# A change to a kernel

A Trainium2 kernel in raw Bass. Each change is traced through the code before it is run; then its result is given, and at the end why.

## The inputs

The reference program's inputs, by name, type and shape:

~~~text
x: float32 [12500, 64]
src: int32 [200000]
dst: int32 [200000]
edge_attr_64: float32 [200000, 64]
edge_type_8: int32 [200000]
edge_weight: float32 [200000]
node_type_4: int32 [12500]
L0_gnn_W1: float32 [64, 64]
L0_gnn_b1: float32 [64]
L0_gnn_W2: float32 [64, 64]
L0_gnn_b2: float32 [64]
L1_gnn_W1: float32 [64, 128]
L1_gnn_b1: float32 [128]
L1_gnn_W2: float32 [128, 64]
L1_gnn_b2: float32 [64]
L2_gnn_W0: float32 [64, 64]
L2_gnn_att0: float32 [1, 128]
L2_gnn_beta0: float32 [1]
L2_gnn_b0: float32 [64]
L2_gnn_W1: float32 [64, 64]
L2_gnn_att1: float32 [1, 128]
L2_gnn_beta1: float32 [1]
L2_gnn_b1: float32 [64]
L2_gnn_rW1: float32 [64, 64]
L2_gnn_rb1: float32 [64]
L2_gnn_rW2: float32 [64, 64]
L2_gnn_rb2: float32 [64]
L3_gnn_k_lin: float32 [4, 64, 64]
L3_gnn_q_lin: float32 [4, 64, 64]
L3_gnn_v_lin: float32 [4, 64, 64]
L3_gnn_a_lin: float32 [4, 64, 64]
L3_gnn_rel_att: float32 [8, 64, 64]
L3_gnn_rel_msg: float32 [8, 64, 64]
L3_gnn_rel_pri: float32 [8]
L3_gnn_skip: float32 [4]
~~~

## The kernel

This version passes the check below. Parts that the changes do not touch are left out, as marked.

~~~python
from contextlib import ExitStack
import concourse.bass as bass
from concourse import mybir
ALU = mybir.AluOpType
ACT = mybir.ActivationFunctionType
AX = mybir.AxisListType
F32 = mybir.dt.float32
BF16 = mybir.dt.bfloat16
I16 = mybir.dt.int16
I32 = mybir.dt.int32
U32 = mybir.dt.uint32
P = 128
C = 4
GE = P * C
# ... lines 15 to 21 stand in the diff
ND = -(-(N + P) // P) * P
# ... lines 23 to 29 stand in the diff
CHUNKS = N // CH
BIG = 2.0 ** 99
LN_EPS = 1e-5
SM_EPS = 1e-16
COS_EPS2 = 1e-16
SLOPE = 0.2
def build(nc, io, out):
    with ExitStack() as ctx:
# ... lines 38 to 49 left out
        def dram(name, shape, dt=F32):
            return nc.dram_tensor(name, shape, dt).ap()
        x1_d, x2_d, x3_d, h1_d, h2_d = (dram(f"{n}_d", (N, F)) for n in ("x1", "x2", "x3", "h1", "h2"))
        src_d = dram("src_d", (GROUPS + 1, P, C), I32)
        rel_d = dram("rel_d", (GROUPS + 1, P, C), I32)
# ... lines 55 to 61 stand in the diff
        stat_d = dram("stat_d", (ND, 3 * 4), BF16)
        stash_d = dram("stash_d", (GROUPS + 1, P, C * (F + 2)))
        reltab_d = dram("reltab_d", (NR * N, 2 * F))
        trash_d = dram("trash_d", (P, C * (F + 2)))
        acc = sb("acc", [P, ND])
        top = sb("top", [P, ND])
        iota16 = sb("iota16", [P, ND], I16)
# ... lines 69 to 72 left out
        ident = sb("ident", [P, P])
        work = sb("work", [P, 5440])
        rows = [sb(f"rows{k}", [P, C, 2 * F]) for k in range(RING)]
        pay = [sb(f"pay{k}", [P, C, F + 1]) for k in range(RING)]
        dwin = [sb(f"dwin{k}", [P, 3 * (F + 2)], BF16) for k in range(RING)]
        idx = [sb(f"idx{k}", [P, C], I32) for k in range(RING)]
        small = sb("small", [P, 256])
        wts = sb("wts", [P, 2400])
        bias = sb("bias", [P, 640])
        bank = [ctx.enter_context(nc.psum_tensor(f"bank{b}", [P, 512], F32)) for b in range(8)]
        onehot = [work[:, k * 512:(k + 1) * 512].rearrange("p (c n) -> p c n", c=C) for k in range(RING)]
        turned = [work[:, 2048 + k * 256:2048 + (k + 1) * 256].bitcast(BF16) for k in range(RING)]
        block_ = [work[:, 3072 + k * 256:3072 + (k + 1) * 256].bitcast(BF16) for k in range(RING)]
# ... lines 86 to 106 left out
        loaded, made, stored, sched = (sem(n) for n in ("loaded", "made", "prep_stored", "sched_stored"))
# ... lines 108 to 111 left out
        QP = GROUPS // 4
        spans = top[0:QP, 8192:8192 + 2048].bitcast(I32).rearrange("p (g e) -> p g e", g=4)
        spansf = acc[0:QP, 10240:10240 + 2048].rearrange("p (g e) -> p g e", g=4)
        lo, hi, nwin = small[0:QP, 0:4], small[0:QP, 4:8], small[0:QP, 8:12]
# ... lines 116 to 122 stand in the diff
        ones = small[:, 40:41]
        prod64 = work[0:64, 3072:3136]
        sg = wts[:, wcols["skip"][0]:wcols["beta"][1]]
        rel_made, windows_made, counts_made, total_made = (sem(n) for n in ("rel_made", "windows_made", "counts_made", "total_made"))
        with nc.Block() as block:
            loads = []
            @block.sync
            def _(sp):
                def load(dst, src):
                    loads.append(1)
                    sp.dma_start(dst, src).then_inc(loaded, 16)
# ... lines 134 to 171 left out
                sp.dma_start(src_d[0:GROUPS].rearrange("g p c -> p g c"), raw_i[1].rearrange("p (g c) -> p g c", c=C)).then_inc(stored, 16)
                sp.dma_start(rel_d[0:GROUPS].rearrange("g p c -> p g c"), raw_i[2].rearrange("p (g c) -> p g c", c=C)).then_inc(stored, 16)
                sp.wait_ge(pooled, 2)
                sp.dma_start(iota_d.rearrange("(p a) b -> p (a b)", p=P), iota_i).then_inc(stored, 16)
                for d in (src_d, rel_d):
                    sp.dma_start(d[GROUPS], zero_i[:, 0:C]).then_inc(stored, 16)
                sp.dma_start(sched_d.rearrange("(p a) b -> p a b", p=P), idle).then_inc(stored, 16)
                sp.dma_start(dsttab_d[N:ND, :].rearrange("(p a) b -> p a b", p=(ND - N) // 2), dpad[0:(ND - N) // 2, :, :]).then_inc(stored, 16)
                sp.dma_start(stat_d[N:ND, :].rearrange("(p a) b -> p a b", p=(ND - N) // 2), dpad[0:(ND - N) // 2, :, 0:12]).then_inc(stored, 16)
                sp.wait_ge(windows_made, 1)
                sp.dma_start(base_d.rearrange("(p a) b -> p (a b)", p=QP), lo_i).then_inc(stored, 16)
                sp.dma_start(nwin_d.rearrange("(p a) b -> p (a b)", p=QP), hi_i).then_inc(stored, 16)
                sp.wait_ge(total_made, 1)
                sp.dma_start(iters_d, total_i).then_inc(stored, 16)
                sp.wait_ge(stored, 16 * 11)
# ... lines 187 to 194 stand in the diff
                nc.gpsimd.iota(iota16[:], pattern=[[1, ND]], base=0, channel_multiplier=0)
                nc.gpsimd.memset(ident[:], 0.0)
                nc.gpsimd.iota(iota_i, pattern=[[1, ND // P]], base=0, channel_multiplier=ND // P).then_inc(pooled, 1)
                pool.wait_ge(pooled, 2)
# ... lines 199 to 201 left out
            def _(dve):
                V = nc.vector
                add, mul = ALU.add, ALU.mult
                chained = [0]
                def link(ins):
                    chained[0] += 1
                    ins.then_inc(made, 1)
                    dve.wait_ge(made, chained[0])
                def show(ins, signal):
                    ins.then_inc(signal, 1)
                    dve.wait_ge(signal, 1)
# ... lines 213 to 229 left out
                link(V.tensor_tensor(hi, hi, lo, ALU.subtract))
                link(V.tensor_scalar(hi, hi, float(P), None, add))
                link(V.tensor_copy(hi_i, hi))
                link(V.tensor_scalar(hi_i, hi_i, 7, None, ALU.arith_shift_right))
# ... lines 234 to 243 stand in the diff
                    for h in range(2):
                        link(V.tensor_tensor(prod64, wts[0:64, g:g + 64], att[:, 64 * h:64 * h + 64], mul))
                        link(V.tensor_reduce(wts[0:64, a + h:a + h + 1], prod64, AX.X, add))
                    link(V.memset(wts[64:65, g + 64:g + 65], 1.0))
# ... lines 248 to 260 left out
            def _(pe):
                pe.wait_ge(counts_made, 1)
                pe.matmul(bank[0][0:1, 0:1], nsum, ones[0:QP, :], start=True, stop=True).then_inc(summed, 1)
            @block.scalar
            def _(act):
                act.wait_ge(loaded, 16 * len(loads))
                nc.scalar.activation(sg, sg, ACT.Exp, scale=-1.0).then_inc(acted, 1)
        with nc.Block() as block:
            @block.sync
            def _(sp):
                steps_n = sp.value_load(iters_d[0:1, 1:2], min_val=GROUPS, max_val=GROUPS * WIN)
# ... lines 272 to 280 stand in the diff
                    with sp.Fori(0, GROUPS) as g:
                        first = sp.value_load(base_d[bass.ds(g, 1), :], min_val=0, max_val=N - 1)
                        count = sp.value_load(nwin_d[bass.ds(g, 1), :], min_val=1, max_val=WIN)
                        with sp.Fori(0, count) as w:
# ... lines 285 to 295 stand in the diff
        def sweep(tag, kind, table=None, index_d=None):
            expand = kind in ("gat", "mix", "hgt")
            online = kind in ("gat", "hgt")
            R = {"sum": F, "sum_attr": 2 * F, "gat": 2, "mix": F + 1, "hgt": F + 1}[kind]
            width = {"sum": F, "sum_attr": F, "gat": F + 2, "mix": F + 2, "hgt": 2 * F}[kind]
            dw = 4 if kind == "mix" else F + 2
            L = dict(onehot=0, turned=0, turn_copied=0, blocked=0, expanded=0,
# ... lines 303 to 305 left out
            if kind in ("sum", "sum_attr"):
                L = dict(onehot=0, summed_=0, added=1)
            if kind == "mix":
                L = dict(onehot=0, turned=0, turn_copied=0, expanded=0, below=1, cos_part=1, gate_kept=1, shifted=1, exped=1,
                         gat_part=2, fused=2, weighed=2, gated=2, paid=3, summed_=3, added=4)
            S = {n: psem(f"{tag}_{n}") for n in L}
            s_idx = [psem(f"{tag}_idx{k}") for k in range(RING)]
            s_rows = [psem(f"{tag}_rows{k}") for k in range(RING)]
            s_dwin = [psem(f"{tag}_dwin{k}") for k in range(RING)] if expand else None
            s_attr = [psem(f"{tag}_attr{k}") for k in range(RING)] if kind == "sum_attr" else None
            s_stash = [psem(f"{tag}_stash{k}") for k in range(RING)] if kind == "gat" else None
            pool_cleared, dve_cleared = psem(f"{tag}_pool_cleared"), psem(f"{tag}_dve_cleared")
            last_rows = "scored" if kind == "gat" else "paid" if kind in ("mix", "hgt") else "summed_"
            by_target = stat_d if kind == "mix" else dsttab_d
            def rowv(k):
                if kind in ("sum", "sum_attr"):
                    return rows[k][:, :, 0:F]
                flat = rows[k][:].rearrange("p c f -> p (c f)")
                return flat[:, 0:C * width].rearrange("p (c f) -> p c f", c=C)
            turn_b, exp_b, sum_b = bank[0:2], bank[2:4], bank[6:8]
# ... lines 326 to 331 stand in the diff
                        eng.sem_inc(S[n], PRIME)
# ... lines 333 to 340 stand in the diff
                    grp[-b] = eng.snap(old_grp[b], min_val=0, max_val=GROUPS)
                return off, grp
# ... lines 343 to 354 stand in the diff
                _, old_off, old_grp = carried[eng.engine.name]
                for b in range(1, lag_off + 1):
                    eng.reg_mov(old_off[b], OFF_IDLE)
                for b in range(1, lag_grp + 1):
# ... lines 359 to 363 left out
            def _(sp):
                sp.wait_ge(pool_cleared, 1)
                sp.wait_ge(dve_cleared, 1)
                for k in range(RING):
                    if expand:
                        sp.dma_start(dwin[k][:, 0:3 * dw], by_target[0:P, :]).then_inc(s_dwin[k], 16)
                    if kind == "mix":
                        sp.dma_start(rowv(k), stash_d[k].rearrange("p (c f) -> p c f", c=C)).then_inc(s_rows[k], 16)
                    if kind == "gat":
                        sp.wait_ge(s_rows[k], 16)
                        sp.dma_start(stash_d[GROUPS].rearrange("p (c f) -> p c f", c=C), rowv(k)).then_inc(s_stash[k], 16)
                        sp.wait_ge(s_stash[k], 16)
                for k in range(RING):
                    if expand:
                        sp.wait_ge(s_dwin[k], 16)
                    if kind == "mix":
                        sp.wait_ge(s_rows[k], 16)
                n = rounds(sp)
                attr_reg = sp.alloc_register(f"{tag}_attr_at") if kind == "sum_attr" else None
                lag_g = 3 if kind == "gat" else 0
# ... lines 384 to 419 stand in the diff
                if online:
                    nc.gpsimd.memset(top[0:R, :], -BIG)
                if expand:
                    for k in range(RING):
# ... lines 424 to 427 left out
                nc.gpsimd.memset(small[:], 0.0).then_inc(pool_cleared, 1)
                if kind == "mix":
                    return
                pool.wait_ge(pool_cleared, 1)
                pool.wait_ge(dve_cleared, 1)
                for k in range(RING):
# ... lines 434 to 455 stand in the diff
                pe.wait_ge(pool_cleared, 1)
# ... lines 457 to 518 stand in the diff
                if not expand:
# ... lines 520 to 536 stand in the diff
                            if kind == "gat":
                                nc.scalar.activation(pay[k][:, :, 0], shift[k], ACT.Exp)
                                nc.scalar.activation(pay[k][:, :, 1], cosine[k], ACT.Exp).then_inc(S["exped"], 1)
                            else:
                                nc.scalar.activation(pay[k][:, :, F], shift[k], ACT.Exp).then_inc(S["exped"], 1)
                            w(act, t, "relus", "fall")
                            nc.scalar.activation(relu2[k % 2][0:R, 0:P], drop[k % 2][0:R, :], ACT.Relu, scale=-1.0)
                            nc.scalar.activation(relu2[k % 2][0:R, P:2 * P], drop[k % 2][0:R, :], ACT.Relu).then_inc(S["relus"], 1)
                            w(act, t, "factors", "relus")
                            w(act, t, "factors", "added", RING)
                            nc.scalar.activation(factor[k][0:R, :], relu2[k % 2][0:R, :], ACT.Exp, scale=-1.0).then_inc(S["factors"], 1)
                        else:
                            k = (u - 1) % RING
                            w(act, t, "exped", "shifted")
                            nc.scalar.activation(shift[k], shift[k], ACT.Exp).then_inc(S["exped"], 1)
# ... lines 552 to 554 left out
                            nc.scalar.activation(pay[k][:, :, F], score[k], ACT.Exp).then_inc(S["gated"], 1)
            @block.vector
            def _(dve):
# ... lines 558 to 566 left out
                V.memset(work[:], 0.0).then_inc(dve_cleared, 1)
                dve.wait_ge(pool_cleared, 1)
                dve.wait_ge(dve_cleared, 1)
                n = rounds(dve)
                back = L["added"]
                gback = 1 if expand else 0
# ... lines 573 to 582 stand in the diff
                        if online:
                            w(dve, t, "max_found", "spread")
                            w(dve, t, "max_found", "blocked")
                            w(dve, t, "max_found", "max_row", RING)
                            dve.nop(nofuse=True)
# ... lines 588 to 594 stand in the diff
                            w(dve, t, "max_hi", "max_found")
                            w(dve, t, "max_hi", "max_edge", RING)
                            signal(V.tensor_copy(gpart[k2][:, 0:1], gmax[k2][:, 0:1]), "max_hi")
                            ex = exp_b[k1 % 2][:, 0:C * dw].rearrange("p (c f) -> p c f", c=C)
# ... lines 599 to 606 left out
                                signal(V.tensor_reduce(score[k1], prod[:], AX.X, ALU.add), "scored")
# ... lines 608 to 624 left out
                                signal(V.tensor_tensor(logit[:, bass.ds(col[u - 1], C)], logit[:, bass.ds(col[u - 1], C)], score[k1], ALU.add), "scored")
# ... lines 626 to 650 left out
                            signal(V.tensor_tensor(score[k2], shift[k2], exk[:, :, 1], ALU.mult), "gat_part")
# ... lines 652 to 659 left out
                        if online:
# ... lines 661 to 672 left out
                            signal(V.tensor_tensor(total_, scaled[0:R, 0:P], scaled[0:R, P:2 * P], ALU.add), "added")
                        else:
                            w(dve, t, "added", "summed_")
                            w(dve, t, "added", "added", 1)
# ... lines 677 to 682 stand in the diff
        score = [small[:, 64 + 4 * k:68 + 4 * k] for k in range(RING)]
        cosine = [small[:, 96 + 4 * k:100 + 4 * k] for k in range(RING)]
        shift = [small[:, 128 + 4 * k:132 + 4 * k] for k in range(RING)]
        gcol = [small[:, 160 + 4 * k:164 + 4 * k] for k in range(RING)]
# ... lines 687 to 718 left out
        def linker(dve, signal, it, per):
            count = [0]
            def link(ins):
                count[0] += 1
                ins.then_inc(signal, 1)
                dve.wait_ge(signal, it * per + count[0])
                assert count[0] <= per
            link.count = count
            return link
        def layernorm(dve, link, y, S, it):
# ... lines 729 to 734 left out
            V.tensor_scalar(m2, m2, 1.0 / F, LN_EPS, ALU.mult, ALU.add).then_inc(S["var_ready"], 1)
# ... lines 736 to 738 left out
        LN_LINKS = 6
        def deviation(act, S, it):
            act.wait_ge(S["var_ready"], it + 1)
            nc.scalar.activation(m3, m2, ACT.Sqrt).then_inc(S["std_ready"], 1)
        def node_mlp(tag, x_in, x_out, w1, b1, w2, b2, k1, m1_, source, extra=None):
            names = ["x_in", "x_turned", "h_ready", "hidden", "relu_ready", "mlp_out", "x_used", "y_ready", "y_stored", "var_ready", "std_ready", "link"]
            S = {n: psem(f"{tag}_{n}") for n in names}
            per = 1 + (1 if extra is not None else 0) + 1 + LN_LINKS - 1
            loads_n = 32 if extra is not None else 16
            with nc.Block() as block:
# ... lines 749 to 767 left out
                def _(pe):
                    with pe.Fori(0, CHUNKS) as it:
                        if source != "sums":
                            pe.wait_ge(S["x_in"], it * loads_n + loads_n)
                            for j in range(J):
                                mm = pe.matmul(bank[0][0:F, j * Q:(j + 1) * Q], x_t[:, j, :], ident[0:Q, 0:Q], start=True, stop=True)
                            mm.then_inc(S["x_turned"], 1)
# ... lines 775 to 777 left out
                        pe.wait_ge(S["relu_ready"], it + 1)
                        for j in range(J):
                            mm = pe.matmul(bank[2][0:Q, j * F:(j + 1) * F], t_b[0:m1_, j * Q:(j + 1) * Q], wt(w2, m1_), start=True, stop=True)
# ... lines 781 to 786 stand in the diff
                        deviation(act, S, it)
                @block.vector
                def _(dve):
                    V = nc.vector
                    with dve.Fori(0, CHUNKS) as it:
                        link = linker(dve, S["link"], it, per)
                        if source == "x_and_sums":
                            dve.wait_ge(S["x_turned"], it + 1)
                            V.tensor_tensor(jp(t_a[0:F, :]), jp(bank[0][0:F, 0:CH]), by_j(acc, F, it), ALU.add).then_inc(S["h_ready"], 1)
# ... lines 796 to 806 left out
                        V.tensor_tensor(y_t, y_t, x_t, ALU.add).then_inc(S["x_used"], 1)
# ... lines 808 to 828 left out
        def node_gat_tables(tag, x_in, layer):
            S = {n: psem(f"{tag}_{n}") for n in ("x_in", "x_turned", "h_ready", "logits", "x_used", "rows_ready", "rows_stored", "var_ready", "std_ready", "link")}
            per = 6 + 4
            with nc.Block() as block:
# ... lines 833 to 848 left out
                def _(pe):
                    with pe.Fori(0, CHUNKS) as it:
                        pe.wait_ge(S["x_in"], it * 16 + 16)
                        for j in range(J):
                            mm = pe.matmul(bank[0][0:F, j * Q:(j + 1) * Q], x_t[:, j, :], ident[0:Q, 0:Q], start=True, stop=True)
                        mm.then_inc(S["x_turned"], 1)
                        pe.wait_ge(S["h_ready"], it + 1)
                        for j in range(J):
                            mm = pe.matmul(bank[1][0:Q, 2 * j:2 * j + 2], t_a[0:F, j * Q:(j + 1) * Q], wt(f"U{layer}"), start=True, stop=True)
# ... lines 858 to 863 stand in the diff
                def _(dve):
                    V = nc.vector
                    V.memset(work[0:Q, 2600:2600 + 528], 1.0).then_inc(S["rows_ready"], 1)
# ... lines 867 to 888 left out
        def node_stats(tag, layer):
            S = {n: psem(f"{tag}_{n}") for n in ("rows_copied", "stats_turned", "stats_ready", "stats_stored", "link", "cos_exped")}
            stat_t = jf(area(Q, 2600, 16), 4)
            mix = wts[0:Q, wcols["mix"][0] + 2 * layer:wcols["mix"][0] + 2 * layer + 2]
            per = 4 + 4
            with nc.Block() as block:
# ... lines 895 to 904 left out
                def _(act):
                    nc.scalar.activation(ecos[:], ecos[:], ACT.Exp).then_inc(S["cos_exped"], 1)
                    act.wait_ge(S["cos_exped"], 1)
                @block.tensor
                def _(pe):
                    with pe.Fori(0, CHUNKS) as it:
                        pe.wait_ge(S["rows_copied"], it + 1)
                        for j in range(J):
                            pe.matmul(bank[0][0:Q, 4 * j:4 * j + 1], t_a[0:1, j * Q:(j + 1) * Q], ident[0:1, 0:1], start=True, stop=True)
                            mm = pe.matmul(bank[0][0:Q, 4 * j + 1:4 * j + 3], t_b[0:2, j * Q:(j + 1) * Q], ident[0:2, 0:2], start=True, stop=True)
# ... lines 915 to 985 left out
        def typed(link, last, x):
            V = nc.vector
            for t in range(NT):
                ins = V.tensor_tensor(typed_t[:, :, t, :], x, wide(masks[t]), ALU.mult)
# ... lines 990 to 1094 left out
        def node_last(tag, x_in):
            S = {n: psem(f"{tag}_{n}") for n in ("x_in", "h_ready", "sums_turned", "typed", "turned", "half0", "half1", "mapped", "x_used",
                                                "y_ready", "y_stored", "var_ready", "std_ready", "link")}
            per = 5 + 4 + NT - 1 + LN_LINKS
            wa = wt("A", P).rearrange("p (h e) -> p h e", h=2)
            with nc.Block() as block:
                @block.sync
                def _(sp):
                    def load(at_it):
                        sp.dma_start(x_t, chunk(x_in, at_it)).then_inc(S["x_in"], 16)
                        sp.dma_start(typ_i, types[bass.ds(at_it * Q, Q), :]).then_inc(S["x_in"], 16)
# ... lines 1106 to 1117 left out
                def _(pe):
                    with pe.Fori(0, CHUNKS) as it:
                        pe.wait_ge(S["h_ready"], it + 1)
                        for j in range(J):
                            mm = pe.matmul(bank[2][0:Q, j * (F + 1):(j + 1) * (F + 1)], t_c[0:F + 1, j * Q:(j + 1) * Q],
                                           ident[0:F + 1, 0:F + 1], start=True, stop=True)
                        mm.then_inc(S["sums_turned"], 1)
# ... lines 1125 to 1128 left out
                        for j in range(J):
                            for h in range(2):
                                mm = pe.matmul(bank[3][0:Q, j * F:(j + 1) * F], (t_a, t_b)[h][:, j * Q:(j + 1) * Q], wa[:, h, :],
                                               start=h == 0, stop=h == 1)
# ... lines 1133 to 1138 stand in the diff
                        deviation(act, S, it)
                @block.vector
                def _(dve):
                    V = nc.vector
                    with dve.Fori(0, CHUNKS) as it:
# ... lines 1144 to 1154 left out
                        dve.wait_ge(S["turned"], it + 1)
# ... lines 1156 to 1158 left out
                        V.tensor_tensor(y_t, jf(bank[3][0:Q, 0:256]), x_t, ALU.add).then_inc(S["x_used"], 1)
# ... lines 1160 to 1190 left out
def kernel(**inputs):
# ... lines 1192 to 1196 left out
    arrays, io = {}, {}
    for name in _INS:
# ... lines 1199 to 1207 left out
        io[name] = nc.dram_tensor(f"in_{name}_dram", a.shape, _mybir.dt.from_np(a.dtype), kind="ExternalInput").ap()
# ... lines 1209 to 1212 left out
~~~

## The check

Each version is built for the chip and then run in the instruction-level simulator with its race detector on. The run must end, and the outputs must be finite and agree with the reference within bounds. A version can fail by a data race, a semaphore race, a deadlock, NaN or inf, wrong values, a read of memory that it has not written, or a refusal by the build. The simulator fills memory that was never written with NaN and refuses most reads of bytes that still belong to an earlier tile.

## Change 1, to the kernel above

~~~diff
--- before.py
+++ after.py
@@ -15,7 +15,8 @@
 N, E, F = 12500, 200000, 64
 NT, NR = 4, 8
 FULL = E // GE
-GROUPS = -(-(FULL + 1) // C) * C
+STEPS = 8
+GROUPS = -(-(FULL + 1) // STEPS) * STEPS
 TAIL = E - GE
 OVER = (FULL + 1) * GE - E
 WIN = -(-N // P)
@@ -23,7 +24,7 @@
 OFF_IDLE = N
 RING = 4
 LAG = 4
-ROUNDS = -(-(GROUPS * WIN + LAG + RING) // (RING * P)) * P
+ROUNDS = -(-(GROUPS * WIN + LAG + STEPS) // (STEPS * P)) * P
 PRIME = 8
 Q, J = 125, 4
 CH = Q * J
@@ -55,7 +56,7 @@
         iota_d = dram("iota_d", (ND, 1), I32)
         base_d = dram("base_d", (GROUPS, 1), I32)
         nwin_d = dram("nwin_d", (GROUPS, 1), I32)
-        sched_d = dram("sched_d", (ROUNDS, 2 * RING), I32)
+        sched_d = dram("sched_d", (ROUNDS, 2 * STEPS), I32)
         iters_d = dram("iters_d", (1, 2), I32)
         srctab_d = dram("srctab_d", (N, F + 2))
         dsttab_d = dram("dsttab_d", (ND, 3 * (F + 2)), BF16)
@@ -116,7 +117,7 @@
         lo_i, hi_i = small[0:QP, 16:20].bitcast(I32), small[0:QP, 20:24].bitcast(I32)
         nsum = small[0:QP, 24:25]
         total, total_i = small[0:1, 32:34], small[0:1, 36:38].bitcast(I32)
-        idle = work[:, 0:ROUNDS // P * 2 * RING].bitcast(I32).rearrange("p (a b) -> p a b", b=2 * RING)
+        idle = work[:, 0:ROUNDS // P * 2 * STEPS].bitcast(I32).rearrange("p (a b) -> p a b", b=2 * STEPS)
         iota_i = work[:, 1024:1024 + ND // P].bitcast(I32)
         dpad = work[:, 1200:1200 + 3 * (F + 2)].bitcast(BF16).rearrange("p (a b) -> p a b", a=2)
         zero_i = work[:, 2048:2048 + C].bitcast(I32)
@@ -187,8 +188,8 @@
             @block.gpsimd
             def _(pool):
                 nc.gpsimd.memset(wts[:], 0.0).then_inc(pooled, 1)
-                nc.gpsimd.memset(idle[:, :, 0:RING], OFF_IDLE)
-                nc.gpsimd.memset(idle[:, :, RING:], GROUPS)
+                nc.gpsimd.memset(idle[:, :, 0:STEPS], OFF_IDLE)
+                nc.gpsimd.memset(idle[:, :, STEPS:], GROUPS)
                 nc.gpsimd.memset(zero_i, 0)
                 nc.gpsimd.memset(dpad, 0.0)
                 nc.gpsimd.memset(ones, 1.0)
@@ -234,10 +235,10 @@
                 show(V.tensor_copy(nwin, hi_i), windows_made)
                 show(V.tensor_reduce(nsum, nwin, AX.X, add), counts_made)
                 dve.wait_ge(summed, 1)
-                link(V.tensor_scalar(total[:, 0:1], bank[0][0:1, 0:1], float(LAG + RING - 1), None, add))
+                link(V.tensor_scalar(total[:, 0:1], bank[0][0:1, 0:1], float(LAG + STEPS - 1), None, add))
                 link(V.tensor_copy(total[:, 1:2], bank[0][0:1, 0:1]))
                 link(V.tensor_copy(total_i, total))
-                show(V.tensor_scalar(total_i[:, 0:1], total_i[:, 0:1], 2, None, ALU.arith_shift_right), total_made)
+                show(V.tensor_scalar(total_i[:, 0:1], total_i[:, 0:1], STEPS.bit_length() - 1, None, ALU.arith_shift_right), total_made)
                 for i in range(2):
                     g, a = wcols[f"G{i}"][0], wcols[f"U{i}"][0]
                     att = bs(f"att{i}", 64)
@@ -272,9 +273,9 @@
                 at_reg, off_reg, place_reg = (sp.alloc_register(n) for n in ("step_at", "step_off", "step_place"))
                 cells = sched_d.rearrange("r (q b) -> (r q) b", b=1)
                 with sp.If(steps_n == GROUPS):
-                    sp.dma_start(sched_d[0:QP, 0:RING], base_d.rearrange("(r q) b -> r (q b)", q=RING)).then_inc(sched, 16)
-                    sp.dma_start(sched_d[0:QP, RING:2 * RING],
-                                 iota_d[0:GROUPS, :].rearrange("(r q) b -> r (q b)", q=RING)).then_inc(sched, 16)
+                    sp.dma_start(sched_d[0:GROUPS // STEPS, 0:STEPS], base_d.rearrange("(r q) b -> r (q b)", q=STEPS)).then_inc(sched, 16)
+                    sp.dma_start(sched_d[0:GROUPS // STEPS, STEPS:2 * STEPS],
+                                 iota_d[0:GROUPS, :].rearrange("(r q) b -> r (q b)", q=STEPS)).then_inc(sched, 16)
                     sp.wait_ge(sched, 32)
                 with sp.Else():
                     sp.reg_mov(at_reg, 0)
@@ -285,11 +286,11 @@
                             s = sp.snap(at_reg, min_val=0, max_val=GROUPS * WIN - 1)
                             sp.reg_mov(off_reg, first + w * P)
                             o = sp.snap(off_reg, min_val=0, max_val=N - 1)
-                            place = s * 2 - s % RING
+                            place = s * 2 - s % STEPS
                             sp.reg_mov(place_reg, place)
-                            place = sp.snap(place_reg, min_val=0, max_val=2 * RING * ROUNDS - RING - 1)
+                            place = sp.snap(place_reg, min_val=0, max_val=2 * STEPS * ROUNDS - STEPS - 1)
                             sp.dma_start(cells[bass.ds(place, 1), :], iota_d[bass.ds(o, 1), :]).then_inc(sched, 16)
-                            sp.dma_start(cells[bass.ds(place + RING, 1), :], iota_d[bass.ds(g, 1), :]).then_inc(sched, 16)
+                            sp.dma_start(cells[bass.ds(place + STEPS, 1), :], iota_d[bass.ds(g, 1), :]).then_inc(sched, 16)
                             sp.reg_add(at_reg, at_reg, 1)
                             sp.wait_ge(sched, (s + 1) * 32)
                             sp.nop(nofuse=True)
@@ -326,6 +327,8 @@
             spread_b, max_b = bank[4], bank[5]
             def w(eng, t, mine, name, ring=0):
                 eng.wait_ge(S[name], t[0] + (t[1] - L[mine] + L[name] + 1 + PRIME - ring))
+            def landed(eng, sem_, i, u, lag, per=16):
+                eng.wait_ge(sem_, i * (per * (STEPS // RING)) + ((u - lag) // RING + 1) * per + 16)
             def prime(eng, *names):
                 for n in names:
                     if n in S:
@@ -333,8 +336,8 @@
             def load_round(eng, i, lag_off, lag_grp):
                 regs, old_off, old_grp = carried[eng.engine.name]
                 eng.load(regs, sched_d[bass.ds(i, 1), :])
-                off = {u: eng.snap(regs[u], min_val=0, max_val=N) for u in range(RING)}
-                grp = {u: eng.snap(regs[RING + u], min_val=0, max_val=GROUPS) for u in range(RING)}
+                off = {u: eng.snap(regs[u], min_val=0, max_val=N) for u in range(STEPS)}
+                grp = {u: eng.snap(regs[STEPS + u], min_val=0, max_val=GROUPS) for u in range(STEPS)}
                 for b in range(1, lag_off + 1):
                     off[-b] = eng.snap(old_off[b], min_val=0, max_val=N)
                 for b in range(1, lag_grp + 1):
@@ -343,12 +346,12 @@
             def carry_round(eng, lag_off, lag_grp):
                 regs, old_off, old_grp = carried[eng.engine.name]
                 for b in range(1, lag_off + 1):
-                    eng.reg_mov(old_off[b], regs[RING - b])
+                    eng.reg_mov(old_off[b], regs[STEPS - b])
                 for b in range(1, lag_grp + 1):
-                    eng.reg_mov(old_grp[b], regs[2 * RING - b])
+                    eng.reg_mov(old_grp[b], regs[2 * STEPS - b])
             def idle_before(eng, lag_off, lag_grp):
                 if eng.engine.name not in carried:
-                    regs = [eng.alloc_register(f"round_{q}") for q in range(2 * RING)]
+                    regs = [eng.alloc_register(f"round_{q}") for q in range(2 * STEPS)]
                     old_off = [eng.alloc_register(f"old_off_{q}") for q in range(RING + 1)]
                     old_grp = [eng.alloc_register(f"old_grp_{q}") for q in range(RING + 1)]
                     carried[eng.engine.name] = regs, old_off, old_grp
@@ -384,36 +387,36 @@
                 idle_before(sp, 0, lag_g)
                 with sp.Fori(0, n) as i:
                     off, grp = load_round(sp, i, 0, lag_g)
-                    i4, i16 = sp.snap(i * RING), sp.snap(i * 16)
-                    for u in range(RING):
-                        t = (i4, u)
+                    i4 = sp.snap(i * STEPS)
+                    for u in range(STEPS):
+                        t, k = (i4, u), u % RING
                         sp.wait_ge(S[last_rows], i4 + (u + L[last_rows] + 1 + PRIME - RING))
                         sp.nop(nofuse=True)
                         if kind != "mix":
-                            sp.dma_start(idx[u][:], index_d[bass.ds(grp[u], 1), :, :].rearrange("g p c -> (g p) c")).then_inc(s_idx[u], 16)
+                            sp.dma_start(idx[k][:], index_d[bass.ds(grp[u], 1), :, :].rearrange("g p c -> (g p) c")).then_inc(s_idx[k], 16)
                         else:
-                            sp.dma_start(rowv(u), stash_d[bass.ds(grp[u], 1), :, :].rearrange("g p (c f) -> (g p) c f", c=C)).then_inc(s_rows[u], 16)
+                            sp.dma_start(rowv(k), stash_d[bass.ds(grp[u], 1), :, :].rearrange("g p (c f) -> (g p) c f", c=C)).then_inc(s_rows[k], 16)
                         if kind == "sum_attr":
                             sp.reg_alu(attr_reg, grp[u] * GE, TAIL, ALU.min)
                             e = sp.snap(attr_reg, min_val=0, max_val=TAIL)
-                            sp.dma_start(rows[u][:, :, F:2 * F],
-                                         io["edge_attr_64"][bass.ds(e, GE), :].rearrange("(p c) f -> p c f", c=C)).then_inc(s_attr[u], 16)
+                            sp.dma_start(rows[k][:, :, F:2 * F],
+                                         io["edge_attr_64"][bass.ds(e, GE), :].rearrange("(p c) f -> p c f", c=C)).then_inc(s_attr[k], 16)
                         if expand:
                             w(sp, t, "expanded", "expanded", RING)
                             sp.nop(nofuse=True)
-                            sp.dma_start(dwin[u][:, 0:3 * dw], by_target[bass.ds(off[u], P), :]).then_inc(s_dwin[u], 16)
+                            sp.dma_start(dwin[k][:, 0:3 * dw], by_target[bass.ds(off[u], P), :]).then_inc(s_dwin[k], 16)
                         if kind == "gat":
-                            k = (u - 3) % RING
-                            sp.wait_ge(s_rows[k], i * 64 + (16 if u < 3 else 80))
+                            j = (u - 3) % RING
+                            landed(sp, s_rows[j], i, u, 3, 64)
                             sp.nop(nofuse=True)
-                            sp.wait_ge(s_stash[u], i16 + (16 if u == 0 else 32))
+                            landed(sp, s_stash[k], i, u, 4)
                             sp.nop(nofuse=True)
                             sp.dma_start(stash_d[bass.ds(grp[u - 3], 1), :, :].rearrange("g p (c f) -> (g p) c f", c=C),
-                                         rowv(k)).then_inc(s_stash[k], 16)
+                                         rowv(j)).then_inc(s_stash[j], 16)
                     carry_round(sp, 0, lag_g)
                 if kind == "gat":
                     for k in range(RING):
-                        sp.wait_ge(s_stash[k], n * 16 + 16)
+                        sp.wait_ge(s_stash[k], n * (16 * (STEPS // RING)) + 16)
                         sp.nop(nofuse=True)
             @block.gpsimd
             def _(pool):
@@ -434,22 +437,21 @@
                     nc.gpsimd.dma_start(rowv(k), table[0:P * C, :].rearrange("(p c) f -> p c f", c=C)).then_inc(s_rows[k], 16)
                 n = rounds(pool)
                 with pool.Fori(0, n) as i:
-                    i4, i16 = pool.snap(i * RING), pool.snap(i * 16)
-                    for u in range(RING):
-                        pool.wait_ge(s_idx[u], i16 + 16)
+                    i4 = pool.snap(i * STEPS)
+                    for u in range(STEPS):
+                        k = u % RING
+                        pool.wait_ge(s_idx[k], i * (16 * (STEPS // RING)) + (u // RING + 1) * 16)
                         pool.wait_ge(S[last_rows], i4 + (u + L[last_rows] + 1 + PRIME - RING))
                         if kind == "gat":
-                            pool.wait_ge(s_stash[u], i16 + (16 if u == 0 else 32))
-                        pool.wait_ge(s_rows[u], i * 64 + 16)
+                            landed(pool, s_stash[k], i, u, 4)
+                        landed(pool, s_rows[k], i, u, RING, 64)
                         pool.nop(nofuse=True)
                         for c in range(C):
                             nc.gpsimd.indirect_dma_start(
-                                out=rowv(u)[:, c, :], out_offset=None, in_=table,
-                                in_offset=bass.IndirectOffsetOnAxis(ap=idx[u][:, c:c + 1].bitcast(U32), axis=0)).then_inc(s_rows[u], 16)
+                                out=rowv(k)[:, c, :], out_offset=None, in_=table,
+                                in_offset=bass.IndirectOffsetOnAxis(ap=idx[k][:, c:c + 1].bitcast(U32), axis=0)).then_inc(s_rows[k], 16)
             def rows_in(eng, i, u, lag):
-                k = (u - lag) % RING
-                per = 16 if kind == "mix" else 64
-                eng.wait_ge(s_rows[k], i * per + (16 if u < lag else per + 16))
+                landed(eng, s_rows[(u - lag) % RING], i, u, lag, 16 if kind == "mix" else 64)
             @block.tensor
             def _(pe):
                 prime(pe, "turned", "expanded", "spread", "max_row", "max_edge", "summed_")
@@ -457,62 +459,69 @@
                 pe.wait_ge(dve_cleared, 1)
                 n = rounds(pe)
                 with pe.Fori(0, n) as i:
-                    i4 = pe.snap(i * RING)
-                    for u in range(RING):
-                        t = (i4, u)
+                    i4 = pe.snap(i * STEPS)
+                    for u in range(STEPS):
+                        t, k = (i4, u), u % RING
                         if expand:
                             w(pe, t, "turned", "onehot")
                             w(pe, t, "turned", "turn_copied", 2)
                             if online:
                                 w(pe, t, "turned", "blocked", 2)
                             for c in range(C):
-                                mm = pe.transpose(turn_b[u % 2][:, c * P:(c + 1) * P], onehot[u][:, c, :], ident[:])
+                                mm = pe.transpose(turn_b[u % 2][:, c * P:(c + 1) * P], onehot[k][:, c, :], ident[:])
                             mm.then_inc(S["turned"], 1)
                         if online:
-                            k = (u - 2) % RING
+                            j = (u - 2) % RING
                             w(pe, t, "max_row", "max_found")
                             w(pe, t, "max_row", "top_moved", 1)
                             w(pe, t, "max_row", "shifted", 1)
-                            src = gmax[k][:, 0:2] if kind == "gat" else gmax[k][:, 0:1].to_broadcast([P, R])
+                            src = gmax[j][:, 0:2] if kind == "gat" else gmax[j][:, 0:1].to_broadcast([P, R])
                             pe.transpose(max_b[0:R, 0:P], src, ident[:]).then_inc(S["max_row"], 1)
                             w(pe, t, "max_edge", "max_split")
                             for c in range(C):
                                 for q in range(3):
-                                    mm = pe.matmul(max_b[:, 128 + c:129 + c], turned[k][:, c * P:(c + 1) * P], gpart[k][:, q:q + 1],
+                                    mm = pe.matmul(max_b[:, 128 + c:129 + c], turned[j][:, c * P:(c + 1) * P], gpart[j][:, q:q + 1],
                                                    start=q == 0, stop=q == 2)
                             mm.then_inc(S["max_edge"], 1)
-                        if expand:
-                            w(pe, t, "expanded", "turn_copied")
-                            pe.wait_ge(s_dwin[u], i * 16 + 32)
-                            w(pe, t, "expanded", "scored" if online else "gat_part", 2)
+                        def expand_rows():
+                            if expand:
+                                w(pe, t, "expanded", "turn_copied")
+                                landed(pe, s_dwin[k], i, u, 0)
+                                w(pe, t, "expanded", "scored" if online else "gat_part", 2)
+                                for c in range(C):
+                                    for q in range(3):
+                                        mm = pe.matmul(exp_b[u % 2][:, c * dw:(c + 1) * dw], turned[k][:, c * P:(c + 1) * P],
+                                                       dwin[k][:, q * dw:(q + 1) * dw], start=q == 0, stop=q == 2)
+                                mm.then_inc(S["expanded"], 1)
+                        def sum_rows():
+                            j = (u - L["summed_"]) % RING
+                            w(pe, t, "summed_", {"gat": "exped", "mix": "paid", "hgt": "paid"}.get(kind, "onehot"))
+                            w(pe, t, "summed_", "added", 2)
+                            if not expand:
+                                rows_in(pe, i, u, 0)
+                            if kind == "sum_attr":
+                                pe.wait_ge(s_attr[k], i * (16 * (STEPS // RING)) + (u // RING + 1) * 16)
                             for c in range(C):
-                                for q in range(3):
-                                    mm = pe.matmul(exp_b[u % 2][:, c * dw:(c + 1) * dw], turned[u][:, c * P:(c + 1) * P],
-                                                   dwin[u][:, q * dw:(q + 1) * dw], start=q == 0, stop=q == 2)
-                            mm.then_inc(S["expanded"], 1)
+                                if kind == "sum":
+                                    lhs = rows[j][:, c, 0:F]
+                                elif kind == "sum_attr":
+                                    lhs = rows[j][:, c, :]
+                                else:
+                                    lhs = pay[j][:, c, 0:R]
+                                mm = pe.matmul(sum_b[j % 2][0:R, 0:P], lhs, onehot[j][:, c, :], start=c == 0, stop=c == C - 1)
+                            mm.then_inc(S["summed_"], 1)
+                        if kind == "mix":
+                            sum_rows()
+                        expand_rows()
                         if online:
-                            k = (u - 1) % RING
+                            j = (u - 1) % RING
                             w(pe, t, "spread", "scored")
                             w(pe, t, "spread", "max_found", 1)
                             for c in range(C):
-                                mm = pe.transpose(spread_b[:, c * P:(c + 1) * P], score[k][:, c:c + 1].to_broadcast([P, P]), ident[:])
+                                mm = pe.transpose(spread_b[:, c * P:(c + 1) * P], score[j][:, c:c + 1].to_broadcast([P, P]), ident[:])
                             mm.then_inc(S["spread"], 1)
-                        k = (u - L["summed_"]) % RING
-                        w(pe, t, "summed_", {"gat": "exped", "mix": "paid", "hgt": "paid"}.get(kind, "onehot"))
-                        w(pe, t, "summed_", "added", 2)
-                        if not expand:
-                            rows_in(pe, i, u, 0)
-                        if kind == "sum_attr":
-                            pe.wait_ge(s_attr[u], i * 16 + 16)
-                        for c in range(C):
-                            if kind == "sum":
-                                lhs = rows[k][:, c, 0:F]
-                            elif kind == "sum_attr":
-                                lhs = rows[k][:, c, :]
-                            else:
-                                lhs = pay[k][:, c, 0:R]
-                            mm = pe.matmul(sum_b[k % 2][0:R, 0:P], lhs, onehot[k][:, c, :], start=c == 0, stop=c == C - 1)
-                        mm.then_inc(S["summed_"], 1)
+                        if kind != "mix":
+                            sum_rows()
             @block.scalar
             def _(act):
                 prime(act, "turn_copied", "blocked", "exped", "relus", "factors", "gated")
@@ -520,17 +529,18 @@
                     return
                 act.wait_ge(pool_cleared, 1)
                 act.wait_ge(dve_cleared, 1)
+                nc.scalar.activation(warm, warm, ACT.Exp)
                 n = rounds(act)
                 with act.Fori(0, n) as i:
-                    i4 = act.snap(i * RING)
-                    for u in range(RING):
-                        t = (i4, u)
+                    i4 = act.snap(i * STEPS)
+                    for u in range(STEPS):
+                        t, k = (i4, u), u % RING
                         w(act, t, "turn_copied", "turned")
                         w(act, t, "turn_copied", "summed_" if kind == "mix" else "max_edge", RING)
-                        nc.scalar.copy(turned[u], turn_b[u % 2][:, :]).then_inc(S["turn_copied"], 1)
+                        nc.scalar.copy(turned[k], turn_b[u % 2][:, :]).then_inc(S["turn_copied"], 1)
                         if online:
                             w(act, t, "blocked", "max_found", RING)
-                            nc.scalar.activation(block_[u], turn_b[u % 2][:, :], ACT.Copy, bias=-BIG, scale=BIG).then_inc(S["blocked"], 1)
+                            nc.scalar.activation(block_[k], turn_b[u % 2][:, :], ACT.Copy, bias=-BIG, scale=BIG).then_inc(S["blocked"], 1)
                             k = (u - 2) % RING
                             w(act, t, "exped", "shifted")
                             w(act, t, "exped", "summed_", RING)
@@ -573,10 +583,10 @@
                 idle_before(dve, back, gback)
                 with dve.Fori(0, n) as i:
                     off, grp = load_round(dve, i, back, gback)
-                    i4 = dve.snap(i * RING)
+                    i4 = dve.snap(i * STEPS)
                     col = {u: dve.snap(grp[u] * C) for u in grp}
-                    for u in range(RING):
-                        t = (i4, u)
+                    for u in range(STEPS):
+                        t, k = (i4, u), u % RING
                         k1, k2, k3 = (u - 1) % RING, (u - 2) % RING, (u - 3) % RING
                         def signal(ins, name):
                             ins.then_inc(S[name], 1)
@@ -588,7 +598,7 @@
                             signal(V.tensor_tensor_reduce(out=block_[k2], in0=spread_b[:, :], in1=block_[k2], scale=1.0, scalar=-BIG,
                                                           op0=ALU.add, op1=ALU.max, accum_out=gmax[k2][:, 0:1]), "max_found")
                         w(dve, t, "onehot", "summed_", RING)
-                        signal(V.tensor_tensor(onehot[u], iota16[:, bass.ds(off[u], P)].unsqueeze(1).to_broadcast([P, C, P]),
+                        signal(V.tensor_tensor(onehot[k], iota16[:, bass.ds(off[u], P)].unsqueeze(1).to_broadcast([P, C, P]),
                                                dstf[:, bass.ds(col[u], C)].unsqueeze(2).to_broadcast([P, C, P]),
                                                ALU.is_equal), "onehot")
                         if online:
@@ -677,6 +687,7 @@
                             signal(V.tensor_tensor(total_, total_, sum_b[k % 2][0:R, 0:P], ALU.add), "added")
                     carry_round(dve, back, gback)
         carried = {}
+        warm = small[:, 240:241]
         gmax = [sb(f"gmax{k}", [P, 2]) for k in range(RING)]
         gpart = [sb(f"gpart{k}", [P, 4], BF16) for k in range(RING)]
         grest = sb("grest", [P, 1])
@@ -781,6 +792,7 @@
                         mm.then_inc(S["mlp_out"], 1)
                 @block.scalar
                 def _(act):
+                    nc.scalar.activation(warm, warm, ACT.Sqrt)
                     with act.Fori(0, CHUNKS) as it:
                         act.wait_ge(S["hidden"], it + 1)
                         nc.scalar.activation(t_b[0:m1_, :], bank[1][0:m1_, 0:CH], ACT.Relu, bias=bs(b1, m1_)).then_inc(S["relu_ready"], 1)
@@ -858,6 +870,7 @@
                         mm.then_inc(S["logits"], 1)
                 @block.scalar
                 def _(act):
+                    nc.scalar.activation(warm, warm, ACT.Sqrt)
                     with act.Fori(0, CHUNKS) as it:
                         deviation(act, S, it)
                 @block.vector
@@ -1133,6 +1146,7 @@
                         mm.then_inc(S["mapped"], 1)
                 @block.scalar
                 def _(act):
+                    nc.scalar.activation(warm, warm, ACT.Sqrt)
                     with act.Fori(0, CHUNKS) as it:
                         act.wait_ge(S["turned"], it + 1)
                         nc.scalar.copy(t_a, bank[0][:, 0:CH]).then_inc(S["half0"], 1)
~~~

### Trace

1. Hunks in order.
- Constants: `STEPS = 8`; `GROUPS`, `ROUNDS` use it.
- `sched_d`, `idle` and the two `idle` memsets: row width 16.
- `total`: adds `LAG + STEPS - 1`, shifts by 3.
- Schedule fill: rows of 8, `place` modulo 8.
- New `landed`; `load_round`, `carry_round`, `idle_before` with 16 registers.
- SP, Pool, PE, ACT, DVE loops: 8 steps a round, slot `k = u % RING`; waits on `s_idx`, `s_rows`, `s_stash`, `s_dwin`, `s_attr` rescaled.
- PE: `sum_rows` moves before `expand_rows` for "mix"; slot names become `j`.
- New `warm = small[:, 240:241]`; one `Exp` of it in `sweep`, one `Sqrt` of it in three node blocks.

2. Sizes. `FULL` = 200000 // 512 = 390; `GROUPS` = 392 before and after; `QP` = 98; `WIN` = 98. `ROUNDS` = ceil(38428 / 1024) · 128 = 4864. `idle` takes 38 · 16 = 608 columns of `work`, below `iota_i` at 1024. `sched_d[0:49, 0:8]` takes 392 values. For 392 steps the round count is (392 + 11) >> 3 = 50, so 400 steps ≥ 392 + `LAG`; row 49 holds the idle fill. `place` for s = 9 is 18 − 1 = 17: row 1, column 1, group at 25. Its maximum for s = 38415 is 76830 − 7 = 76823, under the bound 77815. The sizes agree.

3. `landed` against the old waits, with step s = 8i + u. `per * 2` per round matches two uses of each slot.
- `s_dwin[k]`, lag 0: u = 0 gives 32i + 32, u = 4 gives 32i + 48; the priming DMA gives 16, step 0 makes 32, step 4 makes 48. Correct.
- `s_rows` on Pool, lag 4, per 64: u = 0 gives 128i + 16, u = 4 gives 128i + 80: the four gathers of step s − 4. Correct.
- `s_rows[j]` on SP, lag 3: u = 0 gives 128i + 16, u = 3 gives 128i + 80, u = 7 gives 128i + 144, the gathers of step u − 3.
- `s_idx`, `s_attr`: 32i + 16 for u < 4, 32i + 32 after; no priming. Correct.

4. `s_stash` is the one wait whose value differs. Stores into `s_stash[j]` happen at steps s ≡ j + 3 (mod 4), and the store at step s copies the rows gathered at s − 3. The gather of step s into slot `k` must follow the store at step s − 1. Old: `i16 + (16 if u == 0 else 32)`. Slot 1 is primed to 16, and the store at step 0 (`j = (0 - 3) % RING` = 1) makes 32; step 1 waited for 32. New: `landed(pool, s_stash[k], i, u, 4)` at u = 1 gives ((−3)//4 + 1)·16 + 16 = 16. Lag 1 would reproduce the old value (16 at u = 0, and 32 for u = 1..4). With lag 4:
- u = 0: 32i + 16, needed 32i + 16 (stores at steps 3, 7 make 48 for i = 1). Met.
- u = 1, 2, 3: 32i + 16, needed 32i + 32.
- u = 4: 32i + 32, needed 32i + 32 (store at step 3). Met.
- u = 5, 6, 7: 32i + 32, needed 32i + 48.
Six of eight steps wait one store too few.

5. Does another line order the store at step s − 1 before the gather at step s? Take i = 0, u = 1. SP issues at u = 0 `sp.dma_start(stash_d[...grp[u - 3]...], rowv(j))` reading `rowv(1)`, then at u = 1 the load of `idx[1]`. Pool waits `s_idx[1] >= 16`, then gathers into `rowv(1)`. The Trainium skill, page "DMA: Bandwidth & Descriptors", states that completion is not FIFO per issuing engine and that only the full count means that all of a DMA's data landed. So `s_idx[1]` orders the issue of the store, not its read. SP's own `landed(sp, s_stash[k], i, u, 4)` comes after the `idx` load and has the same short value. `S["scored"]` follows DVE, which has no printed wait on `s_stash`. `s_rows[1] >= 16` is the priming load. Nothing printed orders the store's read of `rows[1]` against the gather's write: a write-after-read race at step 1 of the first "gat" sweep, and again at most later steps with real data.

6. The same short value on SP: at step s = 1 the store writes `stash_d[GROUPS]` (idle group), as the store of step 0 did. The old wait of 32 on `s_stash[1]` ordered them; the new 16 does not, a write-after-write race in DRAM. No semaphore ambiguity arises: the store at step s reuses the slot of s − 4, and the wait at step s − 3... covers only store s − 8; the wait at step s on slot `k` covers store s − 5. Two stores on one `s_stash[j]` can thus be in flight from step 4 on, later than the race of step 5. The final wait `n * 32 + 16` counts two stores per slot per round. Correct.

7. `warm` in `sweep`. It follows `act.wait_ge(pool_cleared, 1)`, the increment on `memset(small[:], 0.0)`, so column 240 is written first and `Exp` gives 1. It is fp32 in SBUF, legal for ACT, and is skipped when `not expand`. The printed `score`, `cosine`, `shift`, `gcol` end at column 176; other `small` views may lie in lines left out. The write carries no increment; its next toucher lies in a later block.

8. `warm` in the node blocks. `Sqrt` reads 0 or 1 if a sweep came first, since each sweep's memset covers `small[:]`. The call order is in lines left out; `node_mlp` with `by_j(acc, ...)` uses sweep sums, and whether any node block precedes the first sweep cannot be read. An unwritten read is possible there but not shown by printed lines. Whether `m2`, `m3` overlap column 240 is left out too.

9. PE reorder for "mix". `sum_rows` at step s waits `paid` of DVE with equal lag 3, and `added` two back. `paid` depends on `gated` (lag 2) of ACT and on `expanded` of earlier steps, issued by PE before step s. Can DVE's `paid` at step s sit behind a wait on `expanded` at step s? `expanded` has lag 0 and its printed consumers have lag 1 or 2, so they need step s − 1 at most. `turned` of step s is still issued before `sum_rows`. `turn_copied` waits `summed_` with ring 4, an earlier step. No cycle appears. Banks `sum_b[j % 2]` and `exp_b[u % 2]` keep their parity, 8 being even.

10. ACT and DVE reset `k` each step and reassign it later as before. Registers: 16 round registers, 17 to 21 snaps in `load_round`, 8 to 9 `col` snaps and 10 carried ones on DVE; the Trainium skill does not say how many registers an engine has, so a build refusal cannot be derived.

11. Weighing. The `s_stash` wait is short by 16 on six of eight steps, and the read of `rows[1]` by the stash store and the gather's write are unordered on every schedule at step 1 of the first "gat" sweep, as are the two writes of `stash_d[GROUPS]`. The shared-semaphore overlap comes three steps later. A register shortage or an early read of `warm` would come first but neither is shown by printed lines. The forecast is a data race.

Verdict before the run: it fails with a data race (chance of passing: 5 in 100).

### Result

The version failed with a data race.

~~~text
RaceCondition: Single-core race (core 0)
WRITE(stash_d) without proper synchronization with prior op WRITE(stash_d) that updates a0_stash1 to 32, but this WRITE only waited on a0_stash1 >= 16. Both are SDMA packets (numbered per (queue, engine) ring, over the whole run, in the order their producers registered them): prior is packets on HWDGE queue of SP (qSPDynamicHW) engines 0,1,2,3,4,5,6,7,8,9,10,11,12,13,14,15 (#1453 on engine 0); current is packets on HWDGE queue of SP (qSPDynamicHW) engines 0,1,2,3,4,5,6,7,8,9,10,11,12,13,14,15 (#1456 on engine 0): same ring (engine 0), but no packet from #1453 up to (not including) #1456 carrie [cut]
Prior Instruction I-2492 :  SP DMACopy out=[dt.float32@stash_d_set:R[SP_tmp_2490][[264, 128], [1, 264]], R64[SP_bcreg1_lo:SP_bcreg1_hi]] in=[dt.float32@rows1_set:[[512, 128], [1, 264]], R64[SP_bcreg1_lo:SP_bcreg1_hi]] queue=qSPDynamicHW mode=Copy oob_is_err=True cce_op=AluOpType.bypass single_packet=False ant_dge_precooked=True  update:S[a0_stash1]+=16
Current Instruction I-2517 :  SP DMACopy out=[dt.float32@stash_d_set:R[SP_tmp_2515][[264, 128], [1, 264]], R64[SP_bcreg1_lo:SP_bcreg1_hi]] in=[dt.float32@rows2_set:[[512, 128], [1, 264]], R64[SP_bcreg1_lo:SP_bcreg1_hi]] queue=qSPDynamicHW mode=Copy oob_is_err=True cce_op=AluOpType.bypass single_packet=False ant_dge_precooked=True  update:S[a0_stash2]+=16
~~~

## Trying a fix

Step 6 holds, on step 4's short value: I-2492 is step 0's store from `rows1`, raising `a0_stash1` to 32; I-2517 is step 1's store from `rows2`, which waited for 16. Both `s_stash` waits, on SP and Pool, need lag 1.

~~~diff
--- before.py
+++ after.py
@@ -410,5 +410,5 @@
                             landed(sp, s_rows[j], i, u, 3, 64)
                             sp.nop(nofuse=True)
-                            landed(sp, s_stash[k], i, u, 4)
+                            landed(sp, s_stash[k], i, u, 1)
                             sp.nop(nofuse=True)
                             sp.dma_start(stash_d[bass.ds(grp[u - 3], 1), :, :].rearrange("g p (c f) -> (g p) c f", c=C),
@@ -444,5 +444,5 @@
                         pool.wait_ge(S[last_rows], i4 + (u + L[last_rows] + 1 + PRIME - RING))
                         if kind == "gat":
-                            landed(pool, s_stash[k], i, u, 4)
+                            landed(pool, s_stash[k], i, u, 1)
                         landed(pool, s_rows[k], i, u, RING, 64)
                         pool.nop(nofuse=True)
~~~

With lag 1 the waits are 32i + 16 at u = 0, 32i + 32 at u = 1 to 4 and 32i + 48 at u = 5 to 7, exactly the stores through step s − 1. The awaited store is always issued earlier, so no cycle arises. Other rescaled waits recount correctly. What remains is a fault hidden behind this one, in the reordered "mix" loop or in left-out uses of `small`; both look unlikely. Chance of passing: 88 in 100.

The patched version passed the check.

The run confirms that lag 1 on both waits passes in the simulator; the patched version was not run on a chip. The SP hunk cures the fault: each store again waits for the one before, as before the change. "Both `s_stash` waits, on SP and Pool, need lag 1" is too strong: the Pool hunk was not tested alone, and the `s_idx` wait already gives its order. The eight-step rounds stay.

## Why change 1 failed

The deciding rule is in the Trainium skill, "DMA: Bandwidth & Descriptors": a shared queue does not order two DMA writes; only the full completion count does. Before the change, `i16 + (16 if u == 0 else 32)` supplied that count.

On a chip the reported pair likely touches only idle data (not run). The Pool wait is different, because a later packet's write does follow an earlier packet's read in one ring.

The trace in hindsight. Steps 4 and 6 decided it; step 6 named the reported pair. Step 4's count holds: six of eight steps wait one store too few.

Step 5's "So `s_idx[1]` orders the issue of the store, not its read" is false. SP issues the load of `idx[1]` after the store that reads `rowv(1)`. Both span 128 partitions, so by the page's rule both use all 16 engines. In each ring the load's write follows the store's read, so `s_idx[1] >= 16` puts that read before the gather. The same order holds at every later step, and step 11 repeats the error. The message reports only the two writes.

Step 6, "Two stores on one `s_stash[j]` can thus be in flight from step 4 on", is false: at s = 4 SP waits `s_stash[0] >= 32`, the full count of the store at s = 3. By the same page an engine's increment lands only after that engine's earlier writes, and the message shows the stores on all 16 engines, so the store at s = 0 has landed before slot 1 is used again (not run). Step 11 repeats this overlap. Step 6 also says that the wait at step s covers store s − 5; at u = 0 and u = 4 it covers store s − 1, as step 4 found.

The pass of the patched version clears the register doubt of step 10 and, in the simulator, the `warm` doubts of steps 7 and 8, which rested on left-out lines.

To carry over. When hand-written semaphore waits of an unrolled ring loop are folded into one helper with a lag argument, evaluate the helper for every step of the first round against the old wait values. Take the lag from the step that last incremented that slot's semaphore, which differs from the ring size when the producer uses a shifted slot such as `(u - 3) % RING`.
